# A change to a kernel

A Trainium2 kernel in raw Bass. Each change is traced through the code before it is run; then its result is given, and at the end why.

## The inputs

From the reference program:

~~~python
kernel_name = 'mk_hybrid_d1_jaxref_r4_739cc8'
~~~

The reference program's inputs, by name, type and shape:

~~~text
L0_attn_a_x: float32 [8, 512, 256]
L0_attn_a_attn_W: float32 [256, 512]
L0_attn_a_attn_b: float32 [512]
L0_attn_a_freq_W: float32 [512, 64]
L0_attn_a_freq_b: float32 [64]
L0_attn_a_out_W: float32 [128, 256]
L0_attn_a_out_b: float32 [256]
L0_attn_a_proj_W: float32 [256, 256]
L0_attn_a_proj_b: float32 [256]
L0_attn_a_identity: float32 [256]
L0_attn_b_Wq: float32 [256, 256]
L0_attn_b_Wk: float32 [256, 256]
L0_attn_b_Wv: float32 [256, 256]
L0_attn_b_Wo: float32 [256, 256]
L0_attn_b_gamma: float32 [16]
L0_attn_b_beta: float32 [16]
L0_ffn_Wg: float32 [256, 1024]
L0_ffn_bg: float32 [1024]
L0_ffn_Wu: float32 [256, 1024]
L0_ffn_bu: float32 [1024]
L0_ffn_Wd: float32 [1024, 256]
L0_ffn_bd: float32 [256]
L0_ffn_Wq: float32 [256, 512]
L0_ffn_keys: float32 [4, 64, 2, 64]
L0_ffn_down_embed: float32 [1024, 256]
L0_ffn_up_embed: float32 [1024, 256]
~~~

## The kernel

This version passes the check below. Parts that the changes do not touch are left out, as marked.

~~~python
from contextlib import ExitStack
import itertools
import math
import concourse.bass as bass
from concourse import mybir
F32 = mybir.dt.float32
F32R = mybir.dt.float32r
BF16 = mybir.dt.bfloat16
U16 = mybir.dt.uint16
I16 = mybir.dt.int16
I32 = mybir.dt.int32
ACT = mybir.ActivationFunctionType
# ... lines 13 to 15 left out
B, T, C = 8, 512, 256
# ... lines 17 to 23 left out
DCD, NEXP, H, NKEYS, KPH = 1024, 1024, 4, 64, 8
FC = DCD // P
NHI = NEXP // NKEYS
ROWS = 96
LQ = NKEYS // NHI
CANDS = 2 * KPH + 2 * (KPH - 2)
PICKED_ABOVE = 16.3
HEADS, FEAT = 16, 16
HEAD_ROWS = 32
# ... lines 33 to 40 left out
START = 1
class Named:
    pass
class ScanSignals:
    def __init__(self, sem, tag):
        self.all = [sem(f"{tag}_{n}") for n in (
            "stats_ready mv_ready var_eps rstd_ready xn_ready xT_psum xT_ready z_psum v_ready gs_ready "
            "f_psum whole_ready turns_ready wave_ready peak_ready peak_eps scale_ready y_ready y_psum "
            "proj_psum x_added g_psum f_begun cols_psum cols_ready dup_ready g1_begun "
        ).split()]
        (self.stats_ready, self.mv_ready, self.var_eps, self.rstd_ready, self.xn_ready, self.xT_psum,
         self.xT_ready, self.z_psum, self.v_ready, self.gs_ready, self.f_psum, self.whole_ready,
         self.turns_ready, self.wave_ready, self.peak_ready, self.peak_eps, self.scale_ready, self.y_ready,
         self.y_psum, self.proj_psum, self.x_added, self.g_psum,
         self.f_begun, self.cols_psum, self.cols_ready,
         self.dup_ready, self.g1_begun) = self.all
class FfnSignals:
    def __init__(self, sem, tag):
# ... lines 59 to 71 stand in the diff
            "stats_ready mv_ready var_eps rstd_ready xn_ready qk_psum qk_ready squared var_ready "
            "head_dev rms_step scaled filled act_read dve_read masked "
            "y_psum y_copied y_turned den_step y_ready "
        ).split()]
        (self.stats_ready, self.mv_ready, self.var_eps, self.rstd_ready, self.xn_ready, self.qk_psum,
         self.qk_ready, self.squared, self.var_ready, self.head_dev, self.rms_step, self.scaled,
         self.filled, self.act_read, self.dve_read, self.masked,
         self.y_psum, self.y_copied, self.y_turned, self.den_step,
         self.y_ready) = self.all
# ... lines 81 to 85 left out
def setup(nc, w, io, sem):
    with ExitStack() as ctx:
# ... lines 88 to 90 left out
        scan_loaded, loaded = sem("scan_loaded"), sem("loaded")
# ... lines 92 to 121 left out
        scan_loads = [
# ... lines 123 to 135 left out
        for j in range(P // HEAD_ROWS):
            rows = slice(HEAD_ROWS * j, HEAD_ROWS * j + FEAT)
# ... lines 138 to 171 left out
        for k in range(KC):
            for q in range(2):
                rows = slice(q * NKEYS, (q + 1) * NKEYS)
# ... lines 175 to 196 left out
        with nc.Block() as block:
            @block.sync
            def _(sp):
# ... lines 200 to 204 left out
                for dst, src in scan_loads:
                    sp.dma_start(dst, src, allow_slow_non_contiguous=True).then_inc(scan_loaded, 16)
# ... lines 207 to 219 left out
                for y in range(2):
                    for a in range(8):
                        sp.dma_start(w.ue[16 * a:16 * a + 16, y:FC:2, :], ue[y, a]).then_inc(w.ue_loaded, 16)
# ... lines 223 to 225 left out
            def _(pool):
# ... lines 227 to 240 left out
                pool.memset(w.sel[:], 0.0).then_inc(steps, 1)
# ... lines 242 to 251 left out
                for h in range(H):
                    rows = w.sel[32 * h:32 * h + 32]
# ... lines 254 to 267 left out
            def _(pe):
                pe.wait_ge(scan_loaded, 16 * len(scan_loads))
                pe.wait_ge(ident_ready, 1)
                for n, (pieces, m, dst, scale) in enumerate(jobs):
# ... lines 272 to 276 left out
                    if pieces[0][0][1] is None:
                        for c, [(src, _)] in enumerate(pieces):
# ... lines 279 to 284 left out
                    for c, products in enumerate(pieces):
                        for k, (lhsT, rhs) in enumerate(products):
                            mm = pe.matmul(out[:, c * width:(c + 1) * width], lhsT, rhs,
                                           start=(k == 0), stop=(k == len(products) - 1))
# ... lines 289 to 295 stand in the diff
                act.activation(w.selb[:], w.sel[:], ACT.Copy)
                act.wait_ge(chain, 12)
                act.wait_ge(bias_cleared, 1)
                for g in range(3):
# ... lines 300 to 303 left out
                for upper, _, whole, made in splits:
                    act.wait_ge(job_out, made)
                    act.activation(upper, whole, ACT.Copy).then_inc(upper_made, 1)
                act.wait_ge(bias_moved, 16 * 5)
            @block.vector
            def _(dve):
# ... lines 310 to 322 left out
                dve.tensor_scalar(brow[0:1, f0:f0 + NF], fq_row[:], 1.0 / TURN, None, ALU.mult).then_inc(chain, 1)
                dve.tensor_scalar(brow[0:1, f0 + NF:f0 + 2 * NF], fq_row[:], 1.0 / TURN, 0.25,
                                  ALU.mult, ALU.add).then_inc(chain, 1)
                dve.wait_ge(chain, 2)
                split_biases(slice(0, NGIVEN), 0)
                for n, (pieces, m, dst, scale) in enumerate(jobs):
# ... lines 329 to 342 left out
                    out, _ = job_bank(n, pieces, m)
# ... lines 344 to 350 left out
                    else:
                        dve.tensor_scalar(dst, out, scale, None, ALU.mult).then_inc(job_out, 1)
# ... lines 353 to 355 left out
                upper, lower, whole, _ = splits[2]
                dve.wait_ge(upper_made, 3)
                dve.tensor_tensor(lower, whole, upper.bitcast(F32), ALU.subtract)
def add_bias(pe, w, out, name, g, times=1):
    a, b = BIAS[name]
    rows = slice(32 * g, 32 * g + 32)
# ... lines 362 to 370 left out
    S = w.scan_signals
# ... lines 372 to 376 left out
    S, rstd = w.scan_signals, w.scan_rstd
# ... lines 378 to 383 left out
def scan_normalise(dve, w, r, tiles=range(2 * TJ)):
    S = w.scan_signals
    for l, j in (divmod(tile, TJ) for tile in tiles):
        if j == 0 or j == tiles[0] % TJ:
            dve.wait_ge(S.rstd_ready, nth(r, 1, 0, l) + START)
        dve.tensor_scalar(w.scan_xn[l][:, j, :], w.x[:, bass.ds(r * 2 * TJ + l * TJ + j, 1), :],
                          w.scan_mv[l][:, j, 0:1], w.scan_rstd[l][:, j:j + 1],
                          ALU.subtract, ALU.mult).then_inc(S.xn_ready, 1)
def ffn_moments(dve, w, S, r, tiles):
    for j in tiles:
        dve.bn_stats(w.stats[:, j, :], w.x[:, bass.ds(r * TJ + j, 1), :]).then_inc(S.stats_ready, 1)
    dve.wait_ge(S.stats_ready, r * TJ + tiles[-1] + 1 + START)
    dve.memset(w.pause[:], 0.0)
    for j in tiles:
        dve.bn_aggr(w.mv[:, j, :], w.stats[:, j, :]).then_inc(S.mv_ready, 1)
def ffn_deviations(pool, w, S, r):
# ... lines 400 to 405 left out
    pool.tensor_tensor(w.shift[:], w.mv[:, :, 0], w.rstd[:], ALU.mult).then_inc(S.shift_step, 1)
    pool.wait_ge(S.shift_step, r + 1 + START)
    pool.tensor_tensor(w.shift[:], w.zeros[:, 0:TJ], w.shift[:], ALU.subtract).then_inc(S.shift_ready, 1)
def ffn_normalise(act, w, S, r):
    act.wait_ge(S.shift_ready, r + 1 + START)
    for j in range(TJ):
        act.activation(w.xn[:, j, :], w.x[:, bass.ds(r * TJ + j, 1), :], ACT.Identity,
                       bias=w.shift[:, j:j + 1], scale=w.rstd[:, j:j + 1]).then_inc(S.xn_ready, 1)
def attn_moments(dve, w, r):
    S = w.attn_signals
# ... lines 416 to 422 left out
    S = w.attn_signals
# ... lines 424 to 428 left out
def attn_normalise(dve, w, r):
    S = w.attn_signals
    dve.wait_ge(S.rstd_ready, r + 1 + START)
    for j in range(TJ):
        dve.tensor_scalar(w.xn[:, j, :], w.x[:, bass.ds(r * TJ + j, 1), :], w.mv[:, j, 0:1],
                          w.rstd[:, j:j + 1], ALU.subtract, ALU.mult).then_inc(S.xn_ready, 1)
def scan_attention(nc, w, sem):
    with ExitStack() as ctx:
# ... lines 437 to 446 left out
        whole, turns, wave = tmp("a_whole", [P, T]), tmp("a_turns", [P, T]), tmp("a_wave", [P, T])
        idle = tmp("a_idle", [P, 1])
        peak, scale = tmp("a_peak", [P, TJ]), tmp("a_scale", [P, TJ, 2])
        bias_cols = ctx.enter_context(nc.sbuf_tensor("a_bias_cols", [P, 2], F32))
        bias_gz = ctx.enter_context(nc.sbuf_tensor("a_bias_gz", [P, P], F32))
        S = w.scan_signals
        NS = len(SHIFTS)
        ROUNDS = B // 2
# ... lines 455 to 458 left out
        with nc.Block() as block:
            @block.vector
            def _(dve):
                for b in range(2, B):
                    dve.wait_ge(w.x_loaded[b], 16)
                def a_round(i, last):
# ... lines 465 to 477 left out
                    for s in range(NS):
# ... lines 479 to 484 left out
                        for l in range(2):
# ... lines 486 to 493 left out
                            dve.reciprocal(scale[l][:], spread(peak[l][:], 2, 2)).then_inc(S.scale_ready, 1)
                            dve.wait_ge(S.scale_ready, nth(i, NS, s, l) + START)
                            if s < NS - 1:
                                dve.wait_ge(S.g_psum, nth(i, NS, s + 1, l) + START)
                                by = spread(scale[l][:].rearrange("p j q -> p (j q)"), 2, NF)
                                if l == 0:
                                    dve.tensor_tensor(gs[l][:, :, 0, :], gb[l][:].rearrange("p (q n) -> p q n", n=NF), by,
                                                      ALU.mult).then_inc(S.gs_ready, 1)
# ... lines 502 to 504 left out
                            else:
                                dve.wait_ge(S.v_ready, nth(i, 1, 0, l) + START)
                                for j in range(TJ):
                                    dve.scalar_tensor_tensor(out=y[l][:, j, :], in0=zb[l][:, j * C:(j + 1) * C],
                                                             scalar=scale[l][:, j, 0:1], in1=v[l][:, j, :],
                                                             op0=ALU.mult, op1=ALU.mult).then_inc(S.y_ready, 1)
                    for l in range(2):
                        dve.wait_ge(S.proj_psum, nth(i, 1, 0, l) + START)
                        xs = w.x[:, bass.ds((i * 2 + l) * TJ, TJ), :].rearrange("p j c -> p (j c)")
                        dve.tensor_tensor(xs, zb[l][:], xs, ALU.add).then_inc(S.x_added, 1)
# ... lines 515 to 518 left out
            def _(pool):
# ... lines 520 to 532 left out
            def _(pe):
# ... lines 534 to 559 left out
                def rows(l):
                    return [xT[l][:, k, :] for k in range(KC)]
                def a_round(i, last):
# ... lines 563 to 593 left out
                    for l in range(2):
                        pe.wait_ge(S.xT_ready, nth(i, 2, 0, l) + START)
                        gain_bias(l, "gq")
                        products(gb[l], P, rows(l), [w.gq[:, k, :] for k in range(KC)]).then_inc(S.g_psum, 1)
                        start_f(l, SHIFTS[0])
                    pe.wait_ge(S.x_added, i * 2 + START)
# ... lines 600 to 623 left out
                    for l in range(2):
# ... lines 625 to 628 left out
                        products(zb[l], C, rows(l), [w.wproj[:, k, :] for k in range(KC)]).then_inc(S.proj_psum, 1)
# ... lines 630 to 637 left out
            def _(act):
                def copy_xT(i, l):
                    act.wait_ge(S.xT_psum, nth(i, 1, 0, l) + START)
                    act.activation(xT[l][:, 0, :], fb[l][:], ACT.Copy)
                    act.activation(xT[l][:, 1, :], gb[l][:], ACT.Copy).then_inc(S.xT_ready, 1)
                def a_round(i, last):
                    def copy_v(l):
                        act.wait_ge(S.z_psum, halves(i, 0, l, 1) + START)
                        act.activation(v[l][:].rearrange("p j c -> p (j c)"), zb[l][:], ACT.Copy).then_inc(S.v_ready, 1)
                    copy_v(0)
                    for s in range(NS):
                        for l in range(2):
                            act.wait_ge(S.f_psum, nth(i, NS, s, l) + START)
                            act.activation(whole[l][:], fb[l][:], ACT.Copy, bias=MAGIC).then_inc(S.whole_ready, 1)
                            if l == 0 and 0 < s < NS - 1:
                                act.wait_ge(S.gs_ready, nth(i, NS, s, 1) + START)
                                act.activation(gb[1][:].rearrange("p (j n) -> p j n", n=P), spread(bias_gz[:], 1, TJ), ACT.Copy
                                               ).then_inc(S.g1_begun, 1)
                            act.wait_ge(S.turns_ready, nth(i, NS, s, l) + START)
                            act.activation(wave[l][:], turns[l][:], ACT.Sin, scale=-SIN_SCALE).then_inc(S.wave_ready, 1)
                        if s == 0:
                            copy_v(1)
                        for l in range(2 if s < NS - 1 else 0):
                            n = SHIFTS[s + 1]
                            blank = w.zeros[:, 0:1]
                            act.wait_ge(S.turns_ready, nth(i, NS, s, l) + START)
                            act.activation(fb[l][:, 0:n], blank.to_broadcast([P, n]), ACT.Identity,
                                           bias=bias_cols[:, 0:1])
                            act.activation(fb[l][:, n:T], blank.to_broadcast([P, T - n]), ACT.Identity,
                                           bias=bias_cols[:, 1:2]).then_inc(S.f_begun, 1)
                        if s < NS - 1:
                            act.wait_ge(S.gs_ready, nth(i, NS, s + 1, 0) + START)
                            act.activation(gs[0][:, :, 1, :], gs[0][:, :, 0, :], ACT.Copy).then_inc(S.dup_ready, 1)
                    for l in range(2):
                        act.wait_ge(S.y_psum, nth(i, 1, 0, l) + START)
                        act.activation(xT[l][:].rearrange("p k t -> p (k t)"), zb[l][:], ACT.Copy).then_inc(S.xT_ready, 1)
                    if not last:
                        for l in range(2):
                            act.wait_ge(S.proj_psum, nth(i, 1, 0, l) + START)
                            copy_xT(i + 1, l)
# ... lines 678 to 680 left out
                act.activation(bias_gz[:], zb[1][:, 0:P], ACT.Copy).then_inc(S.cols_ready, 1)
# ... lines 682 to 684 left out
                with act.Fori(0, ROUNDS - 1) as i:
                    a_round(i, last=False)
                a_round(ROUNDS - 1, last=True)
                ffn_normalise(act, w, w.ffn_signals["f1"], 0)
def experts_ffn(nc, w, io, sem, tag):
    with ExitStack() as ctx:
        def tmp(name, shape, dt=F32):
            return ctx.enter_context(nc.sbuf_tensor(f"{tag}_{name}", shape, dt))
        def psum(name, n):
            return ctx.enter_context(nc.psum_tensor(f"{tag}_{name}", [P, n], F32))
# ... lines 695 to 702 stand in the diff
        E = tmp("E", [P, 2, H, T])
        mid = tmp("mid", [P, 4, T])
        gate = tmp("gate", [P, 2, T])
        held = tmp("held", [P, 4, T])
        reach = tmp("reach", [P, FC, T])
# ... lines 708 to 710 left out
        scoreT, digitsT = tmp("scoreT", [P, LQ, T]), tmp("digitsT", [P, LQ, T], BF16)
# ... lines 712 to 719 left out
        ranking = digitsT[:].rearrange("p q t -> p (q t)").bitcast(F32).rearrange("p (n g i) -> p n g i", g=G, i=KPH)
# ... lines 721 to 727 left out
        count_code = tmp("count_code", [P, G, KPH], I16)
        total, ln_total, inv_total, offset, over, highest_sum = (tmp(n, [P, G]) for n in (
            "total", "ln_total", "inv_total", "offset", "over", "highest_sum"))
        idle, pause = tmp("idle", [P, 2]), tmp("pause", [P, 16])
# ... lines 732 to 743 stand in the diff
        assert len(each) % 3 == 0
        steady = Turns(each, readers, prepare, each, S)
        final = Turns(order, readers, prepare, each, S)
        start = Turns(prepare, readers, [], [], S)
        def wide(turns, name):
            return two[turns.place(name)]
# ... lines 750 to 752 left out
        with nc.Block() as block:
            @block.sync
            def _(sp):
                if tag == "f2":
                    for b in range(B):
                        sp.wait_ge(S.x_added, b + 1 + START)
# ... lines 759 to 762 left out
            def _(dve):
                dve.memset(over_cols[:], 0.0)
                def rest_of_hT(i, turns):
                    dve.wait_ge(*turns.act_has_read(i, ("x", 0)))
                    dve.tensor_tensor(hT[:, 1].rearrange("p k t -> p (k t)"), wide(turns, ("x", 0))[:],
                                      hT[:, 0].rearrange("p k t -> p (k t)").bitcast(F32), ALU.subtract
                                      ).then_inc(S.dve_read, 1)
                def add_x(r):
                    dve.wait_ge(S.mix_used, r * FC + FC + START)
                    xs = w.x[:, bass.ds(r * TJ, TJ), :].rearrange("p j c -> p (j c)")
                    dve.tensor_tensor(xs, acc[:], xs, ALU.add).then_inc(S.x_added, 1)
                def a_round(i, turns, first, last):
# ... lines 775 to 783 left out
                    def highest(t):
                        if t % 2 == 0:
                            dve.wait_ge(S.sim_first, i * 2 + t // 2 + 1 + START)
                        else:
                            dve.wait_ge(*steady.act_has_read(i - 1, ("m", t // 2)))
# ... lines 789 to 815 left out
                    def rank_code(t):
                        need(("half", t))
                        for h in range(H):
                            lo = half_codes[:, h].rearrange("p (q l) n -> p q l n", l=NHI)
                            m = dve.scalar_tensor_tensor(out=digits[:, :, t, h, NHI:], in0=lo[:, :, :, 1],
                                                         scalar=2.0 ** 32, in1=lo[:, :, :, 0], op0=ALU.mult, op1=ALU.add)
                        link(("code", t), m)
                    def gated(f):
                        dve.wait_ge(*turns.act_has_read(i, ("g", f)))
                        dve.scalar_tensor_tensor(out=gated_at[f], in0=wide(turns, ("g", f))[:, T:2 * T],
                                                 scalar=w.bu[:, f:f + 1], in1=gate[:, f % 2, :],
                                                 op0=ALU.add, op1=ALU.mult).then_inc(S.dve_read, 1)
                    highest(0)
                    places(0)
# ... lines 830 to 840 stand in the diff
                            gated(1)
                    dve.tensor_tensor(below, top, top[:, :, :, 0:1].to_broadcast([P, 2, G, KPH]),
                                      ALU.subtract).then_inc(S.below_ready, 1)
                    link("highest_sum", dve.tensor_tensor(highest_sum[:], top[:, 0, :, 0], top[:, 1, :, 0], ALU.add))
                    half_code(TJ - 1)
                    for rect, xs, ys in zip(rects(cand), (top[:, 0, :, 0:2], top[:, 0, :, 2:KPH]),
                                            (top[:, 1], top[:, 1, :, 0:2])):
# ... lines 848 to 873 stand in the diff
                    for rect, out, ys in zip(rects(cand), rects(weight), (expo[:, 1], expo[:, 1, :, 0:2])):
                        link(("weight", ys.shape[-1]), dve.tensor_tensor(out, rect, spread(ys, 2, rect.shape[2]), ALU.mult))
                    with nc.allow_low_precision(reason="whole multiples of 2048 up to 16384"):
                        for rect, rows in zip(rects(cand), (slice(0, 2), slice(2, KPH))):
                            link(("count", rows.start), dve.tensor_reduce(count_code[:, :, rows], rect, AX.X, ALU.add))
                    need(("weight", 2))
                    for rect, rows in zip(rects(weight), (slice(0, 2), slice(2, KPH))):
                        link(("sum", rows.start), dve.tensor_reduce(row_sum[:, :, rows], rect, AX.X, ALU.add))
                    need(("sum", 2))
                    link("rows", dve.tensor_tensor(row_sum, row_sum, expo[:, 0], ALU.mult))
                    need(("count", 2))
                    link("hot_count", dve.tensor_tensor(hot_x, hot_x, spread(count_code[:].bitcast(BF16), 2, NHI), ALU.mult))
# ... lines 886 to 911 left out
                    shifted = scores[:].rearrange("p q t h r -> p q (t h) r")[:, :, :, 0:NHI]
                    hi = sim[:, :, 0, :, 0:NHI]
                    for part in (range(0, 1), range(1, LQ)):
                        for q in part:
                            m = dve.tensor_tensor(shifted[:, q].rearrange("p (t h) r -> p t h r", h=H), hi,
                                                  spread(offset[:].rearrange("p (t h) -> p t h", h=H), 3, NHI), ALU.subtract)
                        m.then_inc(S.shifted, 1)
                    gated(7)
# ... lines 920 to 931 stand in the diff
                        dve.wait_ge(S.heads_added, i * FC + c + 1 + START)
                        dve.tensor_tensor(both[:, 0, :], both[:, 0, :], both[:, 1, :], ALU.add).then_inc(S.mix_step, 1)
                        if c >= 2:
                            dve.wait_ge(S.mix_used, i * FC + c - 1 + START)
                        else:
                            dve.wait_ge(S.mid_used, i * FC + c + 1 + START)
# ... lines 938 to 944 stand in the diff
                                          ).then_inc(S.heads_added, 1)
                    for u in range(UNITS):
                        c, p = u // 2, u % 2
                        two_heads = E[:, c % 2, 2 * p:2 * p + 2].rearrange("p h t -> p (h t)")
                        dve.wait_ge(*turns.act_has_read(i, ("S", u)))
# ... lines 950 to 961 stand in the diff
                            mix(c - 1)
                        if not last and u == 2 * TURN_X_IN + 1:
                            rest_of_hT(i, turns)
                        if last and tag == "f1" and u == 2 * TURN_X_IN + 1:
                            attn_normalise(dve, w, 0)
# ... lines 967 to 976 stand in the diff
            def _(pool):
                def a_round(i, turns, last):
                    for c in range(FC):
                        if c == 3 and not last:
                            ffn_deviations(pool, w, S, i + 1)
                with pool.Fori(0, ROUNDS - 1) as i:
                    a_round(i, steady, last=False)
                a_round(ROUNDS - 1, final, last=True)
                if tag == "f1":
                    attn_deviations(pool, w, 0)
            @block.tensor
            def _(pe):
                def claim(i, turns, name):
                    for wait in turns.free(i, name):
                        pe.wait_ge(*wait)
                    return wide(turns, name)
# ... lines 993 to 997 left out
                def turn_x(i, turns, r):
# ... lines 999 to 1004 left out
                    mm.then_inc(S.filled, 1)
                def similarities(i, turns, n):
# ... lines 1007 to 1010 left out
                    for t in (2 * n, 2 * n + 1):
                        mm = three_products(out[:, (t % 2) * 512:(t % 2 + 1) * 512],
                                            lambda a, k: hT[:, a, k, t * P:(t + 1) * P], lambda a, k: w.wsim[:, a, k, :])
                        mm.then_inc(S.filled if t % 2 else S.sim_half, 1)
                def a_round(i, turns, last):
                    def reaches(n):
# ... lines 1017 to 1021 left out
                        mm.then_inc(S.filled, 1)
                    def gates(f):
                        out = claim(i, turns, ("g", f))
                        for n, weights in enumerate((w.wg, w.wu)):
                            mm = three_products(out[:, n * T:(n + 1) * T], lambda a, k: weights[:, a, k, f * P:(f + 1) * P],
                                                lambda a, k: hT[:, a, k, :])
                        mm.then_inc(S.filled, 1)
                    def mlp_out(f, tiles=range(TJ)):
                        if tiles[0] == 0:
                            pe.wait_ge(*turns.dve_has_read(i, ("g", f)))
                        for j in tiles:
                            mm = pe.matmul(acc[:, j * C:(j + 1) * C], gated_at[f][:, j * P:(j + 1) * P], w.wd[:, f, :],
                                           start=False, stop=True, skip_group_check=True)
                        if tiles[-1] == TJ - 1:
                            mm.then_inc(S.mid_used, 1)
                    late_tiles = iter([(f, j) for f in range(AHEAD, FC) for j in range(TJ)])
                    def late_out(tiles):
                        for f, j in itertools.islice(late_tiles, tiles):
                            mlp_out(f, range(j, j + 1))
                    gates(0)
                    reaches(0)
                    reaches(1)
                    gates(1)
                    reaches(2)
                    reaches(3)
                    pe.wait_ge(S.x_added, i + START)
                    for n in range(2):
# ... lines 1049 to 1057 stand in the diff
                        for t in range(TJ):
                            mm = pe.transpose(out[:, q * T + t * P:q * T + (t + 1) * P],
                                              digits[:, q, t].rearrange("p h r -> p (h r)"), w.identb[:])
                    mm.then_inc(S.filled, 1)
                    for q in range(LQ):
                        if q == 0:
                            pe.wait_ge(S.lo_scores, i * TJ + TJ + START)
                        if q < 2:
                            pe.wait_ge(S.shifted, i * 2 + q + 1 + START)
                        if q % 2 == 0:
                            out = claim(i, turns, ("sz"[q // 2], 0))
# ... lines 1069 to 1074 stand in the diff
                        pe.wait_ge(S.mix_ready, i * FC + c + 1 + START)
                        for j in range(TJ):
# ... lines 1077 to 1110 stand in the diff
                            similarities(i, turns, 0)
                        if c >= 2:
                            experts(c - 2)
                    if not last:
                        similarities(i, turns, 1)
                    experts(FC - 2)
                    experts(FC - 1)
# ... lines 1118 to 1121 left out
                with pe.Fori(0, ROUNDS - 1) as i:
# ... lines 1123 to 1125 left out
            def _(act):
                def upper_of_hT(i, turns):
                    act.wait_ge(*turns.filled(i, ("x", 0)))
                    act.activation(hT[:, 0].rearrange("p k t -> p (k t)"), wide(turns, ("x", 0))[:], ACT.Copy
                                   ).then_inc(S.act_read, 1)
                def copy_sims(i, turns, r):
                    act.activation(idle[:, 0:1], w.eps[:, 0:1], ACT.Silu)
                    for t in range(TJ):
# ... lines 1134 to 1136 left out
                        else:
                            act.wait_ge(*turns.filled(i, name))
                        act.activation(sim_row[:, t * 512:(t + 1) * 512],
                                       wide(turns, name)[:, t % 2 * 512:(t % 2 + 1) * 512], ACT.Copy
                                       ).then_inc(S.act_read if t % 2 else S.sim_first, 1)
                def lower_scores(i, t):
                    if t % 2 == 0:
                        act.wait_ge(S.sim_first, i * 2 + t // 2 + 1 + START)
                    else:
                        act.wait_ge(*steady.act_has_read(i - 1, ("m", t // 2)))
                    act.activation(scores[:, :, t, :, NHI:].rearrange("p q h l -> p h q l"),
                                   sim[:, t, 1].rearrange("p h (q l) -> p h q l", l=NHI), ACT.Copy
                                   ).then_inc(S.lo_scores, 1)
                def a_round(i, turns, last):
                    act.wait_ge(S.mix_ready, i * FC + START)
                    def reaches(n):
                        act.wait_ge(*turns.filled(i, ("r", n)))
                        act.activation(reach[:, 2 * n:2 * n + 2, :].rearrange("p c t -> p (c t)"),
                                       wide(turns, ("r", n))[:], ACT.Silu).then_inc(S.act_read, 1)
                    def gates(f):
                        act.wait_ge(*turns.filled(i, ("g", f)))
                        if f >= 2:
                            act.wait_ge(*turns.dve_has_read(i, ("g", f - 2)))
                        act.activation(gate[:, f % 2, :], wide(turns, ("g", f))[:, 0:T], ACT.Silu, bias=w.bg[:, f:f + 1]
                                       ).then_inc(S.act_read, 1)
                    for f in range(4):
                        gates(f)
                        lower_scores(i, f)
                        if f < 2:
                            reaches(2 * f)
# ... lines 1167 to 1185 stand in the diff
                        if c >= 2 and p == 0:
                            act.wait_ge(S.heads_added, i * FC + c - 1 + START)
                        act.activation(E[:, c % 2, 2 * p:2 * p + 2].rearrange("p h t -> p (h t)"),
                                       wide(turns, ("S", u))[:], ACT.Exp).then_inc(S.act_read, 1)
                        if u == 2 * TURN_X_IN - 3 and not last:
                            ffn_normalise(act, w, S, i + 1)
                        if u == 2 * TURN_X_IN + 1 and not last:
                            upper_of_hT(i, turns)
                    if not last:
                        copy_sims(i, turns, i + 1)
# ... lines 1196 to 1200 left out
class Turns:
    def __init__(self, order, readers, before, each, S):
        self.order, self.reader = order, readers
        self.before, self.each = before, each
        self.S = S
# ... lines 1206 to 1209 left out
    def filled(self, i, name):
        return self.S.filled, i * len(self.each) + len(self.before) + self.order.index(name) + 1 + START
# ... lines 1212 to 1214 left out
    def act_has_read(self, i, name):
        return self._read_to(i, self.order.index(name))[0]
    def dve_has_read(self, i, name):
        return self._read_to(i, self.order.index(name))[-1]
# ... lines 1219 to 1222 left out
    def _read_to(self, i, at):
        waits = []
        past = self.each if self.each else self.order
        reader = self.reader[(self.order if at >= 0 else past)[at][0]]
        for engine, signal in (("act", self.S.act_read), ("dve", self.S.dve_read)):
            if reader in (engine, "both"):
                extra = (self._count(self.order[:at + 1], engine) if at >= 0
                         else -self._count(past[len(past) + at + 1:], engine))
                waits.append((signal, i * self._count(self.each, engine) + self._count(self.before, engine)
# ... lines 1232 to 1236 left out
def linear_attention(nc, w, sem):
    with ExitStack() as ctx:
# ... lines 1239 to 1243 left out
        GROUPS = HEADS // QH
        UNITS = 3 * GROUPS
# ... lines 1246 to 1265 left out
        S = w.attn_signals
        consts, centred, padded = sem("b_consts"), sem("b_centred"), sem("b_padded")
        readers = {"s": "act", "t": "act", "x": "act", "v": "dve", "o": "act", "p": "dve"}
# ... lines 1269 to 1278 left out
        opening = Turns([n for n in each if n not in late], readers, prepare, each, S)
        past_opening = turned
        steady = Turns(each, readers, past_opening, each, S)
        final = Turns([n for n in each if n in s + v[1:] + late] + [("o", 1), ("p", 1)], readers, past_opening, each, S)
        def wide(turns, name):
            return two[turns.place(name)]
        with nc.Block() as block:
            @block.vector
            def _(dve):
# ... lines 1288 to 1291 left out
                def head_deviations(r, p):
# ... lines 1293 to 1298 left out
                    dve.tensor_tensor(z, y, y, ALU.mult).then_inc(S.rms_step, 1)
# ... lines 1300 to 1309 left out
                def values(i, turns, n):
                    dve.wait_ge(*turns.filled(i, ("v", n)))
                    dve.tensor_copy(va[:, 2 * n:2 * n + 2, :, 0:FEAT], wide(turns, ("v", n))[:, 0:2 * C].rearrange(
                        "p (t h f) -> p t h f", t=2, f=FEAT)).then_inc(S.dve_read, 1)
                def take_outputs(i, g):
                    dve.wait_ge(S.y_turned, i * GROUPS + g + START)
                    dve.wait_ge(S.y_psum, i * UNITS + 3 * g + 3 + START)
# ... lines 1317 to 1327 left out
                def add_x(i, turns, n, r):
                    dve.wait_ge(*turns.filled(i, ("p", n)))
                    xs = w.x[:, bass.ds(r * TJ, TJ), :].rearrange("p j c -> p (j c)")
                    dve.tensor_tensor(xs, wide(turns, ("p", n))[:], xs, ALU.add).then_inc(S.dve_read, 1)
                def a_batch(i, turns, first, last, moments_ahead):
                    values(i, turns, 1)
                    for u in range(UNITS):
# ... lines 1335 to 1349 left out
                        if k == 0 and g >= 2:
                            if g == 2 and not first:
                                dve.wait_ge(*turns.filled(i, ("o", 0)))
# ... lines 1353 to 1366 left out
                rows = w.wqk[:].rearrange("p k (g f) -> p k g f", f=FEAT)
                dve.tensor_reduce(mean[:], rows, AX.X, ALU.add).then_inc(centred, 1)
                dve.wait_ge(centred, 1)
                dve.scalar_tensor_tensor(out=rows, in0=spread(mean[:], 3, FEAT), scalar=-1.0 / FEAT, in1=rows,
                                         op0=ALU.mult, op1=ALU.add).then_inc(centred, 1)
# ... lines 1372 to 1387 left out
            def _(pool):
# ... lines 1389 to 1394 left out
            def _(pe):
                def claim(i, turns, name):
                    for wait in turns.free(i, name):
                        pe.wait_ge(*wait)
                    return wide(turns, name)
                def turn(out, rows):
# ... lines 1401 to 1404 left out
                    mm.then_inc(S.filled, 1)
# ... lines 1406 to 1413 left out
                def turn_features(i, turns, r, t):
# ... lines 1415 to 1419 left out
                    mm.then_inc(S.filled, 1)
                def values(i, turns, n):
# ... lines 1422 to 1426 left out
                    mm.then_inc(S.filled, 1)
                def scores(i, turns, u, side):
# ... lines 1429 to 1431 left out
                    outs = [claim(i, turns, ("s", 2 * u + q)) for q in range(2)]
                    for b, (kb, at) in enumerate(BLOCKS[k]):
                        for q, out in enumerate(outs):
                            for j in range(2):
                                rows = slice(HEAD_ROWS * (2 * q + j), HEAD_ROWS * (2 * q + j + 1))
# ... lines 1437 to 1439 left out
                            if b == len(BLOCKS[k]) - 1:
                                mm.then_inc(S.filled, 1)
                def outputs(i, u):
                    g, k = u // 3, u % 3
                    pe.wait_ge(S.masked, i * UNITS + u + 1 + START)
# ... lines 1445 to 1461 left out
                def project(i, turns, n):
# ... lines 1463 to 1468 left out
                    mm.then_inc(S.filled, 1)
# ... lines 1470 to 1527 left out
            def _(act):
                def copy_turned(i, turns, name, rows):
                    act.wait_ge(*turns.filled(i, name))
                    act.activation(rows[:].rearrange("p k t -> p (k t)"), wide(turns, name)[:], ACT.Copy
                                   ).then_inc(S.act_read, 1)
# ... lines 1533 to 1597 left out
        w.sel, w.selb = sb("sel", [P, 2, 8, NHI]), sb("selb", [P, 2, 8, NHI], BF16)
# ... lines 1599 to 1608 left out
        w.ffn_signals = {"f1": FfnSignals(sem, "f1"), "f2": FfnSignals(sem, "f2")}
# ... lines 1610 to 1628 left out
            experts_ffn(nc, w, io, sem, "f1")
# ... lines 1630 to 1668 left out
def kernel(**inputs):
# ... lines 1670 to 1674 left out
    for name in _INPUTS:
        a = _np.ascontiguousarray(inputs[name])
        arrays[f"in_{name}"] = a
        args.append(nc.dram_tensor(f"in_{name}", a.shape, mybir.dt.from_np(a.dtype), kind="ExternalInput").ap())
# ... lines 1679 to 1681 left out
~~~

## The check

Each version is built for the chip and then run in the instruction-level simulator with its race detector on. The run must end, and the outputs must be finite and agree with the reference within bounds. A version can fail by a data race, a semaphore race, a deadlock, NaN or inf, wrong values, a read of memory that it has not written, or a refusal by the build. The simulator fills memory that was never written with NaN and refuses most reads of bytes that still belong to an earlier tile. The race detector takes semaphore waits and drains, with what follows from them, as order. Queue order serves between TensorE's matmuls and transposes, except in the row-tile case below; on another engine it does not order a compute instruction's write after an earlier compute instruction's read, whatever the distance. It also counts as data races, when nothing orders them, two engines on one PSUM bank and 32-partition quadrant, reads included; two matmuls from different row tiles of one tiling mode into one bank and quadrant; and two Pool instructions in which different Q7 cores both read or both write the same 16 partitions, the cores being counted from each operand's start partition. A wait on an engine's compute instruction covers its earlier compute instructions. Most reads of SBUF or PSUM bytes last written under another tensor's name are refused, padding included.

## Change 1, to the kernel above

~~~diff
--- before.py
+++ after.py
@@ -59,13 +59,14 @@
         self.all = [sem(f"{tag}_{n}") for n in (
             "stats_ready mv_ready var_eps rstd_ready shift_step shift_ready xn_ready filled act_read "
             "dve_read sim_half sim_first rank_step below_ready expo_ready total_ready ln_ready digits_ready "
-            "lo_scores shifted heads_added mix_step mix_ready mix_used mid_used x_added "
+            "lo_scores shifted heads_added mix_step mix_ready mix_used mid_used x_added half_turned opening_scores "
         ).split()]
         (self.stats_ready, self.mv_ready, self.var_eps, self.rstd_ready, self.shift_step,
          self.shift_ready, self.xn_ready, self.filled, self.act_read, self.dve_read, self.sim_half,
          self.sim_first, self.rank_step, self.below_ready, self.expo_ready, self.total_ready,
          self.ln_ready, self.digits_ready, self.lo_scores, self.shifted, self.heads_added, self.mix_step,
-         self.mix_ready, self.mix_used, self.mid_used, self.x_added) = self.all
+         self.mix_ready, self.mix_used, self.mid_used, self.x_added, self.half_turned,
+         self.opening_scores) = self.all
 class AttnSignals:
     def __init__(self, sem, tag):
         self.all = [sem(f"{tag}_{n}") for n in (
@@ -289,7 +290,7 @@
                     mm.then_inc(job_done, 1)
             @block.scalar
             def _(act):
-                act.wait_ge(scan_loaded, 16 * len(scan_loads))
+                act.wait_ge(scan_loaded, 16 * (len(scan_loads) - 5))
                 for dst, src in loads:
                     act.dma_start(dst, src, allow_slow_non_contiguous=True).then_inc(loaded, 16)
                 act.wait_ge(steps, 4 + 2 * H)
@@ -695,8 +696,8 @@
         G = TJ * H
         UNITS = 2 * FC
         TURN_X_IN = 4
-        AHEAD = 3
-        LATE_TILES = [(0, 1, 2), (1, 2, 2), (1, 2, 0), (1, 2, 0), (0, 0, 0), (1, 2, 0), (1, 2, 0), (0, 0, 0)]
+        AHEAD = 2
+        LATE_TILES = [(2, 1), (2, 3), (2, 0), (2, 1), (2, 1), (2, 1), (2, 1), (2, 0)]
         two, acc = [psum(f"two{n}", 1024) for n in range(3)], psum("acc", TJ * C)
         xn = w.xn
         hot_x = xn[:].rearrange("p j c -> p (j c)").bitcast(BF16).rearrange("p (g r i) -> p g r i", g=G, i=KPH)
@@ -732,12 +733,12 @@
         S = w.ffn_signals[tag]
         ROUNDS = B
         RANK_STEPS = 44
-        readers = {"x": "both", "m": "act", "r": "act", "g": "both", "d": "both", "s": "act", "z": "dve",
+        readers = {"x": "both", "m": "act", "r": "act", "g": "both", "d": "dve", "s": "act", "z": "dve",
                    "o": "dve", "S": "act", "R": "dve"}
         prepare = [("x", 0), ("m", 0), ("m", 1)]
         dense = [("g", 0), ("r", 0), ("r", 1), ("g", 1), ("r", 2), ("r", 3)] + [("g", f) for f in range(2, FC)]
         sparse = [("d", 0), ("s", 0), ("z", 0)] + [(n, 2 * c + p) for c in range(FC) for n in "SR" for p in range(2)]
-        sparse.insert(len(sparse) - 1, ("o", 0))
+        sparse.append(("o", 0))
         order = dense + sparse
         after = order.index(("R", 2 * TURN_X_IN + 1)) + 1
         each = order[:after] + prepare[:1] + order[after:] + prepare[1:]
@@ -830,11 +831,12 @@
                     one_hot(0)
                     if not first:
                         add_x(i - 1)
-                    gated(0)
                     for t in range(1, TJ):
                         highest(t)
                         half_code(t - 1)
                         places(t)
+                        if t == 1:
+                            gated(0)
                         rank_code(t - 1)
                         one_hot(t)
                         if t == 2:
@@ -848,26 +850,22 @@
                         n, m = xs.shape[-1], ys.shape[-1]
                         link(("cand", m), dve.tensor_tensor(rect, spread(xs, 3, m), spread(ys, 2, n), ALU.add))
                     rank_code(TJ - 1)
-                    gated(2)
                     need(("cand", 2))
                     carry_wait()
                     for g in range(G):
                         m = dve.max(best[:, g, :], cand[:, g, :])
                     link("best", m)
-                    if not last:
-                        ffn_moments(dve, w, S, i + 1, range(0, 2))
-                    gated(3)
+                    gated(2)
                     need("best")
                     carry_wait()
                     for g in range(G):
                         m = dve.match_replace(marked[:, g, :], best[:, g, :], cand[:, g, :], -3.0e38)
                     link("marked", m)
+                    gated(3)
                     link("hot_x", dve.tensor_tensor(hot_x, spread(w.iota_lo[:, 0:NHI, :], 1, G),
                                                     spread(idx[:, 0], 2, NHI), ALU.is_equal))
                     need("marked")
                     link("picked", dve.tensor_scalar(cand, marked, -3.0e38, 2048.0, ALU.is_equal, ALU.mult))
-                    if not last:
-                        ffn_moments(dve, w, S, i + 1, range(2, 4))
                     gated(4)
                     need("picked")
                     dve.wait_ge(S.expo_ready, i + 1 + START)
@@ -920,12 +918,13 @@
                     assert len(steps) == RANK_STEPS, steps
                     dve.wait_ge(*turns.filled(i, ("d", 0)))
                     codes = wide(turns, ("d", 0))[:].bitcast(I16).rearrange("p (q t) -> p q t", t=T)
-                    dve.tensor_scalar(digitsT[:, 2:4, :], codes[:, 2:4, :], 1.0 / 2048, None, ALU.mult
-                                      ).then_inc(S.dve_read, 1)
+                    dve.tensor_scalar(digitsT[:], codes, 1.0 / 2048, None, ALU.mult).then_inc(S.dve_read, 1)
                     dve.wait_ge(*turns.filled(i, ("z", 0)))
                     dve.tensor_copy(scoreT[:, 2:4, :].rearrange("p q t -> p (q t)"), wide(turns, ("z", 0))[:]
                                     ).then_inc(S.dve_read, 1)
-                    if last and tag == "f1":
+                    if not last:
+                        ffn_moments(dve, w, S, i + 1, range(0, 2))
+                    elif tag == "f1":
                         attn_moments(dve, w, 0)
                     def mix(c):
                         both = pairs[c % 2]
@@ -938,7 +937,7 @@
                         dve.wait_ge(S.mix_step, i * FC + c + 1 + START)
                         dve.tensor_tensor(mixed[c % 2], both[:, 0, :], reach[:, c, :], ALU.mult).then_inc(S.mix_ready, 1)
                     def add_heads(c):
-                        dve.wait_ge(*turns.dve_has_read(i, ("R", 2 * c + 1)))
+                        dve.wait_ge(*turns.dve_has_read(i, ("R", 2 * c + 1) if c < FC - 1 else ("o", 0)))
                         if c == 1:
                             dve.wait_ge(S.mid_used, i * FC + 4 + START)
                         dve.tensor_tensor(pairs[c % 2], E[:, c % 2, 0:2], E[:, c % 2, 2:4], ALU.add
@@ -950,12 +949,14 @@
                         dve.wait_ge(*turns.filled(i, ("R", u)))
                         dve.scalar_tensor_tensor(out=two_heads, in0=wide(turns, ("R", u))[:], scalar=PICKED_ABOVE,
                                                  in1=two_heads, op0=ALU.is_gt, op1=ALU.mult).then_inc(S.dve_read, 1)
-                        if u == UNITS - 2:
+                        if u == UNITS - 1:
                             last_rows = E[96:P, c % 2, 0]
                             dve.wait_ge(*turns.filled(i, ("o", 0)))
-                            dve.wait_ge(*turns.dve_has_read(i, ("R", u)))
+                            dve.wait_ge(*turns.dve_has_read(i, ("R", u - 1)))
                             dve.tensor_tensor(last_rows, wide(turns, ("o", 0))[96:P, 0:T], last_rows, ALU.add
                                               ).then_inc(S.dve_read, 1)
+                        if u == 1 and not last:
+                            ffn_moments(dve, w, S, i + 1, range(2, 4))
                         if p == 0 and c >= 1:
                             add_heads(c - 1)
                         if p == 1 and c >= 1:
@@ -967,10 +968,8 @@
                     add_heads(FC - 1)
                     mix(FC - 1)
                 rest_of_hT(0, start)
-                a_round(0, steady, first=True, last=False)
-                with dve.Fori(0, (ROUNDS - 2) // 2) as n:
-                    for m in range(2):
-                        a_round(n * 2 + m + 1, steady, first=False, last=False)
+                for i in range(ROUNDS - 1):
+                    a_round(i, steady, first=(i == 0), last=False)
                 a_round(ROUNDS - 1, final, first=False, last=True)
                 add_x(ROUNDS - 1)
             @block.gpsimd
@@ -1049,9 +1048,8 @@
                         add_bias(pe, w, acc[:, n * 512:(n + 1) * 512], "bd", n, 2)
                     for f in range(2, FC):
                         gates(f)
-                        if f in (3, 4):
-                            mlp_out(f - 3)
-                    mlp_out(AHEAD - 1)
+                        if f in (4, 7):
+                            mlp_out((f - 4) // 3)
                     pe.wait_ge(S.digits_ready, i + 1 + START)
                     out = claim(i, turns, ("d", 0))[:].bitcast(BF16)
                     for q in range(LQ):
@@ -1069,6 +1067,8 @@
                         for t in range(TJ):
                             at = q % 2 * T + t * P
                             mm = pe.transpose(out[:, at:at + P], scores[:, q, t].rearrange("p h r -> p (h r)"), w.ident[:])
+                        if q == 0:
+                            mm.then_inc(S.half_turned, 1)
                         if q % 2:
                             mm.then_inc(S.filled, 1)
                     def experts(c):
@@ -1077,34 +1077,36 @@
                             mm = pe.matmul(acc[:, j * C:(j + 1) * C], mixed[c % 2][:, j * P:(j + 1) * P],
                                            w.ue[:, c, :], start=False, stop=True, skip_group_check=True)
                         mm.then_inc(S.mix_used, 1)
-                    def fill(name, stationary, moving):
-                        u = name[1]
-                        lq, hh = u // 4, u // 2 % 2
-                        out = claim(i, turns, name)
-                        for h in (u % 2 * 2, u % 2 * 2 + 1):
-                            rows = slice(32 * h, 32 * h + 32)
-                            mm = pe.matmul(out[:, (h % 2) * T:(h % 2 + 1) * T],
-                                           stationary[rows, hh].rearrange("r a l -> r (a l)"), moving[rows, lq, :],
-                                           start=True, stop=True)
-                        mm.then_inc(S.filled, 1)
-                    pe.wait_ge(*turns.act_has_read(i, ("s", 0)))
-                    pe.wait_ge(*turns.act_has_read(i, ("d", 0)))
+                    def fill(names, stationary, moving):
+                        outs = [claim(i, turns, name) for name in names]
+                        for out, (_, u) in zip(outs, names):
+                            lq, hh = u // 4, u // 2 % 2
+                            for h in (u % 2 * 2, u % 2 * 2 + 1):
+                                rows = slice(32 * h, 32 * h + 32)
+                                mm = pe.matmul(out[:, (h % 2) * T:(h % 2 + 1) * T],
+                                               stationary[rows, hh].rearrange("r a l -> r (a l)"), moving[rows, lq, :],
+                                               start=True, stop=True)
+                            mm.then_inc(S.filled, 1)
+                    pe.wait_ge(S.opening_scores, i + 1 + START)
+                    pe.wait_ge(*turns.dve_has_read(i, ("d", 0)))
                     for c in range(FC):
                         if c == FC // 2:
                             pe.wait_ge(*turns.dve_has_read(i, ("z", 0)))
-                        for p in range(2):
-                            fill(("S", 2 * c + p), w.sel, scoreT)
-                        late_out(LATE_TILES[c][0])
-                        fill(("R", 2 * c), w.selb, digitsT)
-                        late_out(LATE_TILES[c][1])
+                        fill([("S", 2 * c), ("S", 2 * c + 1)], w.sel, scoreT)
+                        if c < 2:
+                            fill([("R", 2 * c)], w.selb, digitsT)
+                            late_out(LATE_TILES[c][0])
+                            fill([("R", 2 * c + 1)], w.selb, digitsT)
+                        else:
+                            late_out(LATE_TILES[c][0])
+                            fill([("R", 2 * c), ("R", 2 * c + 1)], w.selb, digitsT)
                         if c == FC - 1:
                             out = claim(i, turns, ("o", 0))
                             for t in range(TJ):
                                 mm = pe.matmul(out[96:P, t * P:(t + 1) * P], over_cols[:, t, :], w.ident[:],
                                                start=True, stop=True)
                             mm.then_inc(S.filled, 1)
-                        fill(("R", 2 * c + 1), w.selb, digitsT)
-                        late_out(LATE_TILES[c][2])
+                        late_out(LATE_TILES[c][1])
                         if c == TURN_X_IN and not last:
                             turn_x(i, turns, i + 1)
                         if c == FC - 1 and not last:
@@ -1167,19 +1169,16 @@
                             reaches(2 * f + 1)
                     act.wait_ge(S.below_ready, i + 1 + START)
                     act.activation(expo, below, ACT.Exp).then_inc(S.expo_ready, 1)
-                    for f in range(4, 7):
+                    for f in range(4, FC):
                         gates(f)
                     act.wait_ge(S.total_ready, i + 1 + START)
                     act.activation(ln_total[:], total[:], ACT.Ln, scale=1.0 / 2048).then_inc(S.ln_ready, 1)
-                    gates(7)
                     act.activation(idle[:, 1:2], w.eps[:, 0:1], ACT.Exp)
-                    act.wait_ge(*turns.filled(i, ("d", 0)))
-                    codes = wide(turns, ("d", 0))[:].bitcast(I16).rearrange("p (q t) -> p q t", t=T)
-                    act.activation(digitsT[:, 0:2, :], codes[:, 0:2, :], ACT.Copy, scale=1.0 / 2048
-                                   ).then_inc(S.act_read, 1)
+                    opening = wide(turns, ("s", 0))
+                    act.wait_ge(S.half_turned, i + 1 + START)
+                    act.activation(scoreT[:, 0, :], opening[:, 0:T], ACT.Copy).then_inc(S.opening_scores, 1)
                     act.wait_ge(*turns.filled(i, ("s", 0)))
-                    act.activation(scoreT[:, 0:2, :].rearrange("p q t -> p (q t)"), wide(turns, ("s", 0))[:], ACT.Copy
-                                   ).then_inc(S.act_read, 1)
+                    act.activation(scoreT[:, 1, :], opening[:, T:2 * T], ACT.Copy).then_inc(S.act_read, 1)
                     for u in range(UNITS):
                         c, p = u // 2, u % 2
                         act.wait_ge(*turns.filled(i, ("S", u)))
~~~

### Trace

1. The diff in order.
 - FfnSignals gains `half_turned` and `opening_scores`, in both the name string and the tuple.
 - In setup, the scalar queue waits for `16 * (len(scan_loads) - 5)` instead of the full count.
 - `AHEAD` goes 3 to 2, with a new two-column `LATE_TILES`.
 - Reader of "d" becomes DVE alone. ("o", 0) moves behind ("R", 15).
 - On DVE, `gated(0)`, `gated(2)`, `gated(3)` and both `ffn_moments` calls move.
 - DVE converts all of `digitsT`. `add_heads(7)` waits on "o". The "o" addition moves to u = 15. The DVE loop is unrolled.
 - On PE, `mlp_out` moves, `half_turned` is added, and `fill` takes lists.
 - On ACT, `gates(7)` precedes Ln, and the score copy is split in two.

2. Signals. Both lists end in `x_added half_turned opening_scores`, so the unpacking matches. Two FfnSignals objects add four semaphores. The printed lines do not give the total; growth is small.

3. Setup wait. SP runs `for dst, src in scan_loads: sp.dma_start(...).then_inc(scan_loaded, 16)`, with N transfers outstanding on one semaphore. PE waits for 16N, which only all N can produce. ACT now waits for 16(N-5).
 - Question: do fixed increments meet that value? With all N in flight, 16(N-5) can be built from any N-5 finished transfers, or from portions of more of them.
 - The DMA page of the Trainium skill says completion is not FIFO per issuing engine, and that when transfers in flight share a semaphore, a later one's engine completions can fill an earlier one's count.
 - No printed SP wait separates the last five transfers from the rest. Lines 200 to 204 precede the loop, and the loop body has no wait.
 - The wait can therefore be met by different increments, which is the check's wording for a semaphore race. It makes no difference that ACT next only issues `loads`; the wait itself is ambiguous. The suspicion stands.

4. Late tiles. New rows sum to 3+5+2+3+3+3+3+2 = 24, equal to (8-2)*4. The old rows gave 20 = 5*4. All `mlp_out` groups complete. f = 0 and 1 are issued after gates 4 and 7 by `(f - 4) // 3`.

5. `mid_used`. After c = 0, three late tiles are done; after c = 1, eight, so `mid_used` is 4 within the round.
 - `add_heads(1)` at u = 4 waits for exactly 4.
 - `mix(0)` and `mix(1)` wait for 1 and 2, which precede the sparse part.
 - `add_heads(0)` at u = 2 has no such wait while f = 2 finishes only in c = 1. The definitions of `pairs` and `gated_at` are left out. Nothing printed shows an overlap, so no fault is charged.

6. Turns and slots, three at a time. dense is 0 to 11, d = 12 (slot 0), s = 13 (slot 1), z = 14 (slot 2), S0 = 15, S1 = 16, R0 = 17.
 - x follows R9. R14 = 46, R15 = 47, o = 48, m0 = 49, m1 = 50, giving 51 entries, divisible by 3.
 - PE issues x at c = 4 behind R8 and R9. At c = 7 it issues S14, S15, R14, R15, o, m0. The orders agree.

7. Reader counts. DVE reads d, then z, then R0 onward; R9 then x; R15 then o. ACT no longer increments for d. `last_rows` is head 0, scaled at u = 14, and its addition waits on `("R", u - 1)`. `add_heads(7)` waits on o, which covers R15. These close.

8. Opening scores. PE increments `half_turned` after q = 0, whose four transposes fill floats 0 to 511, one bank of the 1024-float tile. q = 1 writes the other bank while ACT reads the first, so no bank is shared.
 - u = 0 to 3 use `lq` 0, written before `opening_scores`.
 - u = 4 needs `scoreT[:, 1]`. The first `fill` claims both S0 and S1 before any matmul, and S1 takes slot 1 from s, so the ACT read of s is awaited.
 - `scoreT[:, 2:4]` is first used at c = 4 behind the z wait.
 - Round i+1's ACT copy follows a PE transpose later than the old fills. All closed.

9. `digitsT`. The full-tile conversion reads PSUM on DVE as I16 and writes BF16 in SBUF, which is the same instruction form as the old 2:4 slice. PE waits for `dve_has_read(("d", 0))` before any R fill. Round i+1's write follows the "d" fill, later on PE than the old R reads.

10. Moved gates. PE g1 takes slot 0 from g0 and waits for `gated(0)`. Before it, DVE runs `highest(1)`, which waits on the previous round's m0, and its own rank steps. No cycle.
 - ACT `gates(4)` needs `gated(2)`, which follows `below_ready` on DVE before the `expo_ready` wait. No cycle.
 - ACT `gates(7)` now precedes Ln and needs `gated(5)`. Its position against the `ln_ready` wait lies in lines left out, so no verdict rests on it.

11. Moments. Calls for tiles 0 and 1 after z, and tiles 2 and 3 at u = 1, still increment `stats_ready` in sequence. The second call's `stats_ready` wait also covers the first `memset(w.pause)`. ACT normalises at u = 5, after pool sees `mv_ready`; DVE at u = 1 needs only R1, so no loop forms. The old `mv` values were read before x was turned.

12. Unrolled DVE rounds. i runs 0 to 6 with the same thresholds `i * k`, `first` only at 0, then the final round 7. Semaphore totals are unchanged.

13. Weighing. The slot, bank and count changes in the expert network close where visible. The ordering of `gated(5)` and the storage of `pairs[0]` remain unseen. The partial wait on `scan_loaded` is present in setup, before any of that, and does not depend on hidden aliasing. The forecast is a semaphore race there.

Verdict before the run: it fails with a semaphore race (chance of passing: 30 in 100).

### Result

The version failed with a semaphore race.

~~~text
SemaphoreRace: Activation (I-412) waits for semaphore $216 scan_loaded >= 64, which can be met by SP (I-57) (incremented it to 16), SP (I-58) (incremented it to 32), SP (I-59) (incremented it to 48), SP (I-60) (incremented it to 64) and also by SP (I-62) (incremented it to 96), SP (I-63) (incremented it to 112), SP (I-64) (incremented it to 128), SP (I-65) (incremented it to 144): on hardware the wait may pass after either.
~~~

## Trying a fix

Step 3 found this. With nine loads, `16 * (len(scan_loads) - 5)` is the message's 64: I-57 to I-60 or I-62 to I-65 can meet it. Making SP wait for 64 before its fifth load orders the rest behind the first four and keeps ACT's early start.

~~~diff
--- before.py
+++ after.py
@@ -204,5 +204,7 @@
                     sp.dma_start(w.x[:, b * TJ:(b + 1) * TJ, :],
                                  io.x[b].rearrange("(j p) c -> p j c", p=P)).then_inc(w.x_loaded[b], 16)
-                for dst, src in scan_loads:
+                for n, (dst, src) in enumerate(scan_loads):
+                    if n == len(scan_loads) - 5:
+                        sp.wait_ge(scan_loaded, 16 * n)
                     sp.dma_start(dst, src, allow_slow_non_contiguous=True).then_inc(scan_loaded, 16)
                 load_x(0)
~~~

SP issues the last five loads only after the first four have counted to 64, so no later increment can help meet the wait of ACT. The total stays 144 for PE, and SP waits only on its own earlier transfers, so no cycle forms. The remaining risk is a second fault behind this one: storage of `pairs[0]` against the later `mlp_out(2)`, or the order of `gated(5)` and Ln, both partly in left-out lines. Chance of passing: 77 in 100.

The patched version passed the check.

The pass confirms that the count of 64 now names the first four loads; the patched version was not run on a chip. The patch cures the fault and keeps ACT's early start. It gives up the overlap of those four loads with the last five on SP, and it holds back what SP issues after them, `load_x(0)` first. Another place to mend is ACT's wait: `16 * len(scan_loads)` there would keep SP's overlap and give up the early start. A second semaphore for the last five loads would keep both, if PE and any other waiter for the full count waited on both semaphores (not run).

## Why change 1 failed

The deciding rule is the checker's rule for a wait for at least a count: an increment that the wait does not count is safe when it is ordered after the wait, or after the increments that the wait counted. In the failing version the last five loads had neither order. Before the change ACT waited for `16 * len(scan_loads)`, which left no increment out.

On a chip the wait could pass with the first four loads only partly landed, since the engine completions of later loads can fill their count. Whether that harms is unclear: the printed ACT lines after it issue `loads`, copy `w.sel`, which waits on `steps`, and make the `upper` copies of `splits`, which wait on `job_out`. None is shown reading a `scan_loads` destination, and parts of the block are left out (not run).

The trace in hindsight. The forecast was right, and step 3 decided it, by the real cause. One phrase there is false: the printed check names a semaphore race but does not define it as a wait met by different increments; the message does. The pass of the patched version settles for the checker what step 5 left open on `pairs` and `gated_at`, and what step 10 left open on `gated(5)` against `ln_ready`; both rested on left-out lines. It also bears out the closures on slots, reader counts, the split score copy and the unrolled rounds. Step 11 is wrong that DVE at u = 1 needs only R1: it also waits for `turns.act_has_read(i, ("S", u))`. ACT reads S1 before it normalises at u = 5, so the conclusion that no loop forms still holds.

To carry over. When a change lowers a wait on a semaphore shared by several DMAs in flight, check whether only one set of increments can reach the new value; short of the full total, it names particular transfers only where every increment that it does not count is ordered after the wait or after the increments that it counts.
